# A change to a kernel

A Trainium2 kernel in raw Bass. Each change is traced through the code before it is run; then its result is given, and at the end why.

## The inputs

From the reference program:

~~~python
kernel_name = 'mk_gnn_resnorm_d4_gnn_r8_0f7d98'
~~~

The reference program's inputs, by name, type and shape:

~~~text
x: float32 [6250, 128]
src: int32 [100000]
dst: int32 [100000]
edge_type_8: int32 [100000]
edge_weight: float32 [100000]
node_type_8: int32 [6250]
L0_gnn_weights: float32 [4, 128, 128]
L1_gnn_w_comp_k: float32 [8, 4]
L1_gnn_w_basis_k: float32 [4, 16384]
L1_gnn_w_comp_q: float32 [8, 4]
L1_gnn_w_basis_q: float32 [4, 16384]
L1_gnn_w_comp_v: float32 [8, 4]
L1_gnn_w_basis_v: float32 [4, 16384]
L1_gnn_w_comp_a: float32 [8, 4]
L1_gnn_w_basis_a: float32 [4, 16384]
L1_gnn_relation_pri: float32 [8, 8]
L1_gnn_relation_att: float32 [8, 8, 16, 16]
L1_gnn_relation_msg: float32 [8, 8, 16, 16]
L1_gnn_loop_weight: float32 [128, 128]
L1_gnn_bias: float32 [128]
L2_gnn_W_l: float32 [128, 128]
L2_gnn_W_r: float32 [128, 128]
L2_gnn_att: float32 [4, 32]
L2_gnn_bias: float32 [128]
L3_gnn_Wq: float32 [128, 128]
L3_gnn_bq: float32 [128]
L3_gnn_Wk: float32 [128, 128]
L3_gnn_bk: float32 [128]
L3_gnn_Wv: float32 [128, 128]
L3_gnn_bv: float32 [128]
L3_gnn_Wo: float32 [128, 128]
L3_gnn_bo: float32 [128]
~~~

## The kernel

This version passes the check below. Parts that the changes do not touch are left out, as marked.

~~~python
from contextlib import ExitStack
import concourse.bass as bass
from concourse import mybir
ALU = mybir.AluOpType
ACT = mybir.ActivationFunctionType
AX = mybir.AxisListType
F32 = mybir.dt.float32
BF16 = mybir.dt.bfloat16
I32 = mybir.dt.int32
P = 128
N = 6250
E = 100000
D = 128
# ... lines 14 to 17 left out
BASES = 4
G = 4
SLOTS = 4
EC = -(-E // (P * G * SLOTS)) * G * SLOTS
# ... lines 22 to 24 left out
CH = -(-((E + NBLK * P - 1) // P) // (G * SLOTS)) * G * SLOTS
# ... lines 26 to 44 left out
NBD = NBLK + NBLK % 2
NPD = NBD * P
# ... lines 47 to 50 left out
EPS = 1e-5
# ... lines 52 to 61 left out
def tools(nc, k, ctx, phase):
    def sb(name, shape, dt=F32):
        return ctx.enter_context(nc.sbuf_tensor(f"{phase}_{name}", shape, dt))
    def ps(name, shape, dt=F32):
        return ctx.enter_context(nc.psum_tensor(f"{phase}_{name}", shape, dt))
    def sem(name):
        semaphore = nc.alloc_semaphore(f"{phase}_{name}")
        k.semaphores.append(semaphore)
        return semaphore
# ... lines 71 to 112 left out
        sb, ps, sem = tools(nc, k, ctx, "const")
# ... lines 114 to 133 left out
def load_edges(nc, k, key, fields, rec, keys, fill, prepare, stack=None, shared=None):
    with ExitStack() as own:
        ctx = stack if stack is not None else own
        sb, ps, sem = tools(nc, k, ctx, prepare)
# ... lines 138 to 145 left out
        step = sem("step")
# ... lines 147 to 193 left out
def load_beside(nc, k, key, fields, rec, keys, fill, prepare, stack, shared):
    sb, ps, sem = tools(nc, k, stack, prepare)
# ... lines 196 to 215 left out
    def _(sp):
        sp.wait_ge(padded, 2)
        for field, home in zip([key, *fields], homes):
            sp.dma_start(home[:, 0:EMAIN], field[0:EMAIN * P].rearrange("(p c) -> p c", p=P)).then_inc(loaded, 16)
            sp.dma_start(home[0:rest, EMAIN:EMAIN + 1], field[EMAIN * P:E].rearrange("(p c) -> p c", c=1)).then_inc(loaded, 16)
# ... lines 221 to 227 left out
        for n, home in enumerate(homes):
# ... lines 229 to 231 left out
    _, _, sem = tools(nc, k, None, name)
    step = sem("step")
# ... lines 234 to 244 left out
def histogram(nc, k, keys, counts, name, shared=None):
    with ExitStack() as ctx:
        sb, ps, sem = tools(nc, k, ctx, name)
        batch = 2 * G
        steps = EC // batch // 2
# ... lines 250 to 252 left out
        total = ps("total", [HIS, P])
# ... lines 254 to 256 left out
        measured = sem("measured")
# ... lines 258 to 271 left out
        def _(act):
            for n in range(2 * steps):
                if n >= 2:
                    act.wait_ge(act_hot, n - 1)
                for g in range(own, by_act):
                    c = n * batch + g
                    last = nc.scalar.activation(apart[:, n % 2, g - own, :], k.count[:], ACT.Abs, bias=keys[:, 1, c:c + 1],
                                                scale=-1.0)
                last.then_inc(measured, 1)
                act.wait_ge(summed, n + 1)
                act.wait_ge(measured, n + 1)
                nc.scalar.activation(oh_lo[:, n % 2, own:by_act, :], apart[:, n % 2, :, :], ACT.Relu, bias=1.0,
                                     scale=-1.0).then_inc(act_hot, 1)
        @block.vector
        def _(dve):
            nc.vector.memset(zero[:], 0.0).then_inc(zeroed, 1)
            with dve.Fori(0, steps) as i:
                for b in range(2):
# ... lines 290 to 293 left out
                    mark(nc, oh_lo[:, b, 0:own, :], k.numbers, keys[:, 1, own_part]).then_inc(onehots, 1)
            dve.wait_ge(summed, 2 * steps + 2)
# ... lines 296 to 314 left out
        sb, _, sem = tools(nc, k, stack, name)
# ... lines 316 to 381 left out
def place_edges(nc, k, counts, first_place, o, name, stack, shared):
    sb, ps, sem = tools(nc, k, stack, name)
# ... lines 384 to 429 left out
    def _(dve):
        steps = [0]
        def chain(ins):
            ins.then_inc(d, 1)
            steps[0] += 1
            dve.wait_ge(d, steps[0])
# ... lines 436 to 474 left out
def scatter_edges(nc, k, rec, keys, first_place, table, name):
    with ExitStack() as ctx:
        sb, ps, sem = tools(nc, k, ctx, name)
# ... lines 478 to 557 left out
        def _(dve):
            def hot(n, s):
                here = bass.ds(n * G, G)
                mark(nc, oh_hi[:, s, :, :], k.numbers, keys[:, 0, here])
                mark(nc, oh_lo[:, s, :, :], k.numbers, keys[:, 1, here]).then_inc(onehots, 1)
# ... lines 563 to 601 left out
def read_order(nc, k, table, o, breaks, fields, name, stack=None, shared=None):
    with ExitStack() as own:
        ctx = stack if stack is not None else own
        sb, ps, sem = tools(nc, k, ctx, name)
        half = QT // 2
        lst = sb("lst", [TQ, QT, P * 4])
        before = sb("before", [TQ, QT, 4])
# ... lines 609 to 695 left out
def read_edges(nc, k, table, o, name, stack, banks, shared):
    sb, _, sem = tools(nc, k, stack, name)
# ... lines 698 to 712 left out
    rows = table[LEAD:LEAD + CU * P, :].rearrange("(q p e) f -> p q (e f)", q=QU, e=P)
# ... lines 714 to 718 left out
    def _(sp):
        for h in range(2):
            here = slice(h * here_q, (h + 1) * here_q)
# ... lines 722 to 753 left out
def read_breaks(nc, k, table, o, breaks, name, stack, shared):
    sb, ps, sem = tools(nc, k, stack, name)
# ... lines 756 to 759 left out
    before = sb("before", [TU, QU, 4])
# ... lines 761 to 776 left out
    rows_before = table[LEAD - 1:LEAD - 1 + CU * P, :].rearrange("(q p e) f -> p q e f", q=QU, e=P)[:, :, 0, :]
    @shared.sync
    def _(sp):
        sp.dma_start(lst[:], table[LEAD:LEAD + CU * P, :].rearrange("(q p e) f -> p q (e f)", q=QU, e=P)).then_inc(loaded, 16)
# ... lines 781 to 819 left out
def hop(nc, k, o, table_in, table_out, name, tally=None, rank=None, shared=None, listed=None):
    with ExitStack() as ctx:
        sb, ps, sem = tools(nc, k, ctx, name)
        total = sb("total", [P, NBLK, D])
# ... lines 824 to 836 left out
        pieces = [slice(n * NBLK // 7, (n + 1) * NBLK // 7) for n in range(7)]
# ... lines 838 to 846 left out
        if rank is not None:
            keys, rec, first_place, next_place, places, at_column, groups = rank
# ... lines 849 to 983 left out
        def _(dve):
# ... lines 985 to 990 left out
            def add(n, b):
                blocks = load_blocks(nc, dve.engine, o.block[:, bass.ds(n * G, G)], G)
                dve.wait_ge(summed, n + SLOTS + 1)
                for g in range(G):
                    dve.wait_ge(added, n * G + g + 2 * G - 1)
                    here = (total, odd)[g % 2][:, bass.ds(blocks[g], 1), :]
                    nc.vector.tensor_tensor(here, here, sums[:, b, g:g + 1, :], ALU.add).then_inc(added, 1)
            def rank_hot(r, s):
                here = bass.ds(at_column + r * G, G)
                mark(nc, oh_hi[:, s, :, :], k.numbers, keys[:, 0, here])
                mark(nc, oh_lo[:, s, :, :], k.numbers, keys[:, 1, here]).then_inc(onehots, 1)
# ... lines 1002 to 1035 left out
            def a_round(i, first, ranks):
                for s in range(DEEP):
# ... lines 1038 to 1048 left out
                    if ranks:
# ... lines 1050 to 1052 left out
                        elif not (first and s == 0):
# ... lines 1054 to 1066 left out
        def _(sp):
            home = table_out.rearrange("(b p) f -> p b f", p=P)
# ... lines 1069 to 1071 left out
            for n, here in enumerate(pieces):
                sp.wait_ge(joined, n + 1)
                sp.dma_start(home[:, here, :], total[:, here, :]).then_inc(stored, 16)
            sp.wait_ge(stored, 16 * len(pieces))
    return placed
def scatter_ranked(nc, k, shared, rec, places, table, name, placed):
    sent = [nc.alloc_semaphore(f"{name}_sent{s}") for s in range(SLOTS)]
    k.semaphores.extend(sent)
    @shared.gpsimd
    def _(pool):
        pool.wait_ge(placed, 1)
        for c in range(EC):
            nc.gpsimd.indirect_dma_start(table, bass.IndirectOffsetOnAxis(ap=places[:, c:c + 1], axis=0),
# ... lines 1085 to 1091 stand in the diff
    wch = wg * G
    windows = GROUPS // wg
    lag = wg + 6
    batch = 16 // wg
    rows_by = P if att is None else P + D
    per = wch // strips
    length = per * P
    at = D if values_at is not None else 0
    sums_of = heads * (2 if peaks else 1)
    width = at + sums_of
    hots = lag + 2
    ring = lag + 1 if values_at is not None else RING if ringed else 4
    with ExitStack() as ctx:
        sb, ps, sem = tools(nc, k, ctx, name)
        rows = sb("rows", [P, ring, G, row])
# ... lines 1107 to 1109 left out
        deep = head if att is None else head + 1
# ... lines 1111 to 1164 left out
        crossed = sem("crossed")
        carried = sem("carried")
        came = sem("came")
        topped = sem("topped")
        gapped = sem("gapped")
        turned_back = sem("turned_back")
        lowered = sem("lowered")
        raised = sem("raised")
        factored = sem("factored")
        changed = sem("changed")
# ... lines 1175 to 1181 stand in the diff
        other_sums = own[:].rearrange("p b (x g) f -> p (b x) (g f)", x=2)
        brk_h = o.breaks
        def sums_of_group(m):
            return other_sums if m >= last_own and (m - last_own) % 2 == 0 else sums
        def window(n, r):
            w, rest = divmod(n - r, wg)
            return w if rest == 0 and 0 <= w < windows else None
        @block.sync
        def _(sp):
            for n, here in enumerate((slice(0, batch), slice(batch, windows))):
                count = here.stop - here.start
                for s in range(strips):
# ... lines 1194 to 1207 stand in the diff
                sp.dma_start(tile, home).then_inc(reloaded, 16)
                sp.wait_ge(reloaded, 16)
        @block.gpsimd
        def _(pool):
            for n in range(GU if ringed else GROUPS):
                s = n % ring
                if n >= ring:
                    pool.wait_ge(weighed if at else scored, n - ring + 1 + (NBLK // G if ringed else 0))
                    pool.sem_inc(running, 1)
                for g in range(G):
                    c = n * G + g
                    nc.gpsimd.indirect_dma_start(rows[:, s, g, :], None, table,
                                                 bass.IndirectOffsetOnAxis(ap=index[:, c:c + 1], axis=0),
                                                 ).then_inc(got[s], 16)
        @block.scalar
        def _(act):
            def window_of(t):
                return t // wg, t % wg * G
            for n in range(slots):
# ... lines 1227 to 1242 left out
                if att is not None and 0 <= t < GROUPS:
# ... lines 1244 to 1246 left out
                    nc.scalar.copy(pair[:, t % 2, :, :, head:deep].rearrange("p g h a -> p g (h a)"),
                                   rows[:, t % ring, :, D:D + heads]).then_inc(joined, 1)
                w = window(n, wg + 4)
# ... lines 1250 to 1254 left out
                w = window(n, wg + 5)
# ... lines 1256 to 1260 left out
        def _(pe):
# ... lines 1262 to 1265 left out
            for n in range(slots):
# ... lines 1267 to 1275 left out
                if 0 <= t < GROUPS:
                    b = t % 2
                    blocks = load_blocks(nc, pe.engine, o.block[:, t * G:(t + 1) * G], G)
# ... lines 1279 to 1281 left out
                    if att is not None:
                        pe.wait_ge(got[t % ring], (t // ring + 1) * 16 * G)
                    for g in range(G):
                        last = nc.tensor.matmul(own[:, b, g, :], onehot_t[:, b, g, :], spread[:, bass.ds(blocks[g], 1), :],
                                                start=True, stop=(att is None))
                        if att is not None:
# ... lines 1288 to 1291 left out
                if 0 <= m < GROUPS:
# ... lines 1293 to 1298 left out
                    elif m >= 1:
# ... lines 1300 to 1306 left out
                    else:
                        pe.wait_ge(raised, m // wg + 1)
                    for g in range(G):
                        term = terms[:, m % 2, g, :] if at else weights[:, m // wg % 2, m % wg * G + g, :]
# ... lines 1311 to 1313 left out
                w = window(n, wg + 1)
                if w is not None:
                    pe.wait_ge(scored, (w + 1) * wg)
# ... lines 1317 to 1324 left out
                w = window(n, wg + 2)
# ... lines 1326 to 1333 left out
                w = window(n, wg + 3)
# ... lines 1335 to 1342 left out
                w = window(n, wg + 4)
# ... lines 1344 to 1350 left out
                w = window(n, wg + 6)
# ... lines 1352 to 1356 left out
        def _(dve):
            steps = [0]
            def step(ins):
                steps[0] += 1
                ins.then_inc(d, 1)
            def settled():
                dve.wait_ge(d, steps[0])
# ... lines 1364 to 1373 left out
            def add_sums(m):
# ... lines 1375 to 1380 left out
                if m % wg == 0 and m >= wg:
                    dve.wait_ge(rescaled, m // wg)
                here = total[:, bass.ds(at_block[0], G), :]
                nc.vector.tensor_tensor(here, here, sums_of_group(m)[:, :, 0:width], ALU.add).then_inc(added, 1)
            for n in range(slots + 1):
                first, second, third, fourth = window(n, wg + 2), window(n, wg + 3), window(n, wg + 4), window(n, wg + 5)
# ... lines 1387 to 1394 left out
                if n == 0:
                    if loops is None:
                        nc.vector.memset(total[:], 0.0)
                    if att is not None:
                        nc.vector.tensor_copy(numbers[:, P:P + D], att)
# ... lines 1400 to 1402 left out
                for at_once in (2 * n - 4, 2 * n - 3) if loops is not None and 2 <= n <= 2 + 2 * PIECES else ():
                    left, loop_scores, x, bias = loops
                    piece, part = divmod(at_once, 4)
                    if at_once > 4 * PIECES:
                        continue
                    here = slice(min(piece, PIECES - 1) * PIECE, min(piece + 1, PIECES) * PIECE)
                    mine = left[:, here, 0:D]
                    settled()
                    if piece == PIECES:
                        step(nc.vector.tensor_tensor(x, x, bias.rearrange("p (a f) -> p a f", a=1)
                                                     .to_broadcast([P, NBD, D]), ALU.add))
                    elif part == 0:
                        step(nc.vector.tensor_tensor(mine, mine, spread[:, here, :], ALU.add))
                    elif part == 1:
                        step(nc.vector.scalar_tensor_tensor(out=mine, in0=mine, scalar=0.0,
                                                            in1=numbers[:, P:P + D].rearrange("p (a f) -> p a f", a=1)
                                                            .to_broadcast([P, PIECE, D]), op0=ALU.max, op1=ALU.mult))
                    elif part == 2:
# ... lines 1421 to 1426 left out
                if loops is not None and n == 3 + 2 * PIECES:
                    settled()
                    step(nc.vector.memset(total[:], 0.0))
                w = window(n, wg)
                if w is not None and w % batch == 0:
                    here = slice(w, min(w + batch, windows))
# ... lines 1433 to 1453 left out
                if 0 <= t < GROUPS:
# ... lines 1455 to 1471 left out
                    elif att is None:
                        nc.vector.tensor_tensor(pair[:, b, :, :, :].rearrange("p g h f -> p g (h f)"), own[:, b, :, :],
                                                rows[:, t % ring, :, 0:D], ALU.mult).then_inc(paired, 1)
                    else:
                        nc.vector.scalar_tensor_tensor(out=pair[:, b, :, :, 0:head],
                                                       in0=own[:, b, :, :].rearrange("p g (h f) -> p g h f", h=heads),
                                                       scalar=0.0, in1=att.rearrange("p (a h f) -> p a h f", a=1, h=heads)
                                                       .to_broadcast([P, G, heads, head]),
# ... lines 1480 to 1488 left out
                if 0 <= t < GROUPS:
                    w, c = t // wg, t % wg * G
                    dve.wait_ge(paired, t + 1)
                    if w >= 2 and t % wg == 0:
# ... lines 1493 to 1495 left out
                    if att is not None:
# ... lines 1497 to 1505 left out
                if second is not None:
                    here = slice(1 + second * strips, 1 + (second + 1) * strips)
# ... lines 1508 to 1529 left out
                if fourth is not None:
# ... lines 1531 to 1535 left out
                    if w >= 2:
                        dve.wait_ge(summed, (w - 1) * wg)
                        if at:
                            dve.wait_ge(weighed, (w - 1) * wg)
                            dve.wait_ge(widened, (w - 1) * wg)
                    if peaks:
# ... lines 1542 to 1546 left out
                if at and 0 <= m < GROUPS:
                    w, c = m // wg, m % wg * G
                    held = numbers[:, rows_by + w % 2 * wch * heads:rows_by + (w % 2 + 1) * wch * heads].rearrange(
                        "p (c h) -> p c h", h=heads)
                    if m % wg == 0:
# ... lines 1552 to 1556 left out
                    nc.vector.tensor_tensor(
                        terms[:, m % 2, :, 0:D].rearrange("p g (h f) -> p g h f", h=heads),
                        rows[:, m % ring, :, values_at:values_at + D].rearrange("p g (h f) -> p g h f", h=heads),
                        held[:, c:c + G, :].rearrange("p g (h a) -> p g h a", a=1)
                        .to_broadcast([P, G, heads, head]), ALU.mult).then_inc(weighed, 1)
# ... lines 1562 to 1568 left out
                w = window(n, wg + 6)
                if w is not None and w >= 1:
# ... lines 1571 to 1574 left out
                    if peaks:
# ... lines 1576 to 1581 left out
                w = window(n, wg + 7)
                if w is not None and w >= 1:
                    at_block = load_blocks(nc, dve.engine, o.block[:, w * wch:w * wch + 1], 1)
                    dve.wait_ge(factors_ok, w)
                    dve.wait_ge(added, w * wg)
                    by = small[:, 6 * strips:6 * strips + sums_of]
                    here = total[:, bass.ds(at_block[0], 1), :].rearrange("p a f -> p (a f)")
                    if at:
                        mine = here[:, 0:D].rearrange("p (h f) -> p h f", h=heads)
                        nc.vector.scalar_tensor_tensor(
                            out=mine, in0=by[:, 0:heads].rearrange("p (h a) -> p h a", a=1).to_broadcast([P, heads, head]),
# ... lines 1593 to 1595 left out
def weigh_and_sum(nc, k, o, index, table, spread, total, name):
    heads = 8
    row = 2 * D + heads
    with ExitStack() as ctx:
        sb, ps, sem = tools(nc, k, ctx, name)
# ... lines 1601 to 1630 left out
        def _(act):
            def list_rows(n, s):
                act.wait_ge(weighed, n + 1)
                nc.scalar.copy(ring[:, s, :], index[:, bass.ds(n * G, G)]).then_inc(listed, 1)
# ... lines 1635 to 1666 left out
        def _(pe):
            def spread_own(n, b):
                blocks = load_blocks(nc, pe.engine, o.block[:, bass.ds(n * G, G)], G)
# ... lines 1670 to 1697 left out
        def _(dve):
# ... lines 1699 to 1710 left out
            def a_round(i, first):
                for s in range(SLOTS):
# ... lines 1713 to 1715 left out
                    if adding:
                        blocks = load_blocks(nc, dve.engine, o.block[:, bass.ds(n * G - 2 * G, G)], G)
# ... lines 1718 to 1753 left out
            for n in (GROUPS - 2, GROUPS - 1):
                blocks = load_blocks(nc, dve.engine, o.block[:, n * G:(n + 1) * G], G)
# ... lines 1756 to 1758 left out
PIECE = 10
PIECES = NBD // PIECE
# ... lines 1761 to 1775 left out
def layernorm(nc, k, x, out, name, shared=None):
    with ExitStack() as ctx:
        sb, ps, sem = tools(nc, k, ctx, name)
# ... lines 1779 to 1781 left out
        root = sb("root", [P, NBD])
        scale = sb("scale", [P, NBD])
# ... lines 1784 to 1787 left out
        step = sem("step")
        scaled = sem("scaled")
        stored = sem("stored")
        block = open_block(nc, ctx, shared)
        spread = lambda t, n: t[:, n * PIECE:(n + 1) * PIECE].rearrange("p (b a) -> p b a", a=1).to_broadcast([P, PIECE, D])
        @block.vector
        def _(dve):
            chain = in_steps(dve, step)
            dve.sem_inc(summed, 2)
            for n in range(PIECES):
# ... lines 1798 to 1801 left out
                nc.vector.tensor_tensor(here, here, spread(mean, n), ALU.subtract).then_inc(centred, 1)
# ... lines 1803 to 1806 left out
            dve.wait_ge(summed, PIECES + 2)
            chain(nc.vector.tensor_scalar(var[:], var[:], 1.0 / D, EPS, ALU.mult, ALU.add))
            dve.wait_ge(deviated, 1)
            chain(nc.vector.reciprocal(scale[:], root[:]))
            for n in range(PIECES):
                here = x[:, n * PIECE:(n + 1) * PIECE, :]
                nc.vector.tensor_tensor(here, here, spread(scale, n), ALU.mult).then_inc(scaled, 1)
        @block.scalar
        def _(act):
            for n in range(PIECES):
                act.wait_ge(centred, n + 1)
                act.wait_ge(summed, n + 1)
                nc.scalar.activation(square[:, n % 2, :, :], x[:, n * PIECE:(n + 1) * PIECE, :],
                                     ACT.Square).then_inc(squared, 1)
            act.wait_ge(step, 2 * PIECES + 1)
            nc.scalar.activation(root[:], var[:], ACT.Sqrt).then_inc(deviated, 1)
        if out is not None:
            @block.sync
            def _(sp):
                full = NBLK - 1
                sp.wait_ge(scaled, PIECES)
# ... lines 1828 to 1832 left out
        sb, ps, sem = tools(nc, k, ctx, name)
# ... lines 1834 to 1911 left out
def type_weights(nc, k, node_type, comps, mix, name, shared=None):
    with ExitStack() as ctx:
        sb, ps, sem = tools(nc, k, ctx, name)
# ... lines 1915 to 1918 left out
        part = sb("part", [P, 2, NBD, 4 * BASES])
        step = sem("step")
# ... lines 1921 to 1935 left out
        def _(dve):
# ... lines 1937 to 1941 left out
            for t in range(TYPES):
                chain(nc.vector.tensor_single_scalar(is_type[:, t % 2, :], kind[:], float(t), ALU.is_equal))
                chain(nc.vector.tensor_tensor(
                    part[:, t % 2, :, :],
                    is_type[:, t % 2, :].rearrange("p (b a) -> p b a", a=1).to_broadcast([P, NBD, 4 * BASES]),
                    comp[:, t:t + 1, :].to_broadcast([P, NBD, 4 * BASES]), ALU.mult))
                chain(nc.vector.tensor_tensor(mix[:], mix[:], part[:, t % 2, :, :], ALU.add))
def relation_weights(nc, k, att, msg, pri, att_sb, msg_sb, name, shared=None):
    head = D // HEADS1
    with ExitStack() as ctx:
        sb, ps, sem = tools(nc, k, ctx, name)
# ... lines 1953 to 1957 left out
        def _(dve):
# ... lines 1959 to 1962 left out
            nc.vector.scalar_tensor_tensor(out=a, in0=a, scalar=float(head) ** -0.5,
                                           in1=priority[:].rearrange("p (t a) -> p t a", a=1)
                                           .to_broadcast([P, TYPES * HEADS1, head]), op0=ALU.mult, op1=ALU.mult)
        @block.sync
        def _(sp):
            sp.dma_start(priority[:], row_on_all(pri.rearrange("t h -> (t h)"))).then_inc(loaded, 16)
            sp.wait_ge(cleared, 1)
            for source, out in ((att, att_sb), (msg, msg_sb)):
                for h in range(HEADS1):
                    sp.dma_start(out[h * head:(h + 1) * head, :, h * head:(h + 1) * head],
# ... lines 1973 to 1981 left out
def relation_tables(nc, k, bases, att_sb, msg_sb, mix, queries, table, name, shared=None):
    with ExitStack() as ctx:
        sb, ps, sem = tools(nc, k, ctx, name)
# ... lines 1985 to 1987 left out
        scaled = sb("scaled", [P, 4, D])
# ... lines 1989 to 2010 left out
        def _(sp):
# ... lines 2012 to 2014 left out
            with sp.Fori(0, NBD // 2) as i:
                for b in range(2):
# ... lines 2017 to 2019 left out
                    sp.dma_start(table[:, bass.ds(n * P, P), :].rearrange("t p f -> p t f"),
# ... lines 2021 to 2090 left out
        def _(dve):
# ... lines 2092 to 2096 left out
            def step(n, b, saved):
                for basis in range(BASES):
                    for j, out in enumerate((queries[:, bass.ds(n, 1), :], kv[:, 0:1, :], kv[:, 1:2, :])):
                        part = based[:, j:j + 1, basis, :]
                        by = mix[:, bass.ds(n, 1), j * BASES + basis:j * BASES + basis + 1].rearrange("p a b -> p (a b)")
                        if basis == 0:
# ... lines 2103 to 2105 left out
                            made = nc.vector.tensor_scalar(out, part, by, None, ALU.mult)
                        else:
                            dve.wait_ge(d, n * 12 + (basis - 1) * 3 + j + 1)
                            made = nc.vector.scalar_tensor_tensor(out=out, in0=part, scalar=by, in1=out,
# ... lines 2110 to 2117 left out
def early_weights(nc, k, pairs, rows, att, att_row, linear, name, shared):
    with ExitStack() as ctx:
        sb, ps, sem = tools(nc, k, ctx, name)
        raw = sb("raw", [P, len(pairs), D])
# ... lines 2122 to 2130 left out
        spread = sem("spread")
        @shared.sync
        def _(sp):
            for n, (_, source) in enumerate(pairs):
                sp.dma_start(raw[:, n, :], source).then_inc(loaded, 16)
            sp.dma_start(att_column[:], att.rearrange("h (f a) -> (h f) a", a=1)).then_inc(loaded, 16)
# ... lines 2137 to 2140 left out
        def _(pe):
            pe.wait_ge(loaded, 16 * len(pairs) + 16)
            for n in range(len(pairs)):
                nc.tensor.transpose(turned[:, n // 4, n % 4 * D:(n % 4 + 1) * D], raw[:, n, :], k.ident[:])
            pe.wait_ge(spread, 1)
            nc.tensor.matmul(linear_ps[:, 0:HEADS2], raw[:, 0, :], att_by_head[:], start=True, stop=True).then_inc(turned_ok, 1)
        @shared.vector
        def _(dve):
            nc.vector.tensor_reduce(of_head[:], k.ident[:].rearrange("p (h f) -> p h f", h=HEADS2), AX.X,
                                    ALU.add).then_inc(headed, 1)
            dve.wait_ge(loaded, 16 * len(pairs) + 16)
            dve.wait_ge(headed, 1)
            nc.vector.tensor_scalar(att_by_head[:], of_head[:], att_column[:, 0:1], 0.2, ALU.mult, ALU.mult).then_inc(spread, 1)
# ... lines 2154 to 2157 left out
            for n, (out, _) in enumerate(pairs):
                nc.vector.tensor_copy(out, turned[:, n // 4, n % 4 * D:(n % 4 + 1) * D])
def norm_project(nc, k, w, bias, outputs, stores, name):
    width = w.shape[1]
    pairs = NBD // 2
    per_store = 5
    with ExitStack() as ctx:
        sb, ps, sem = tools(nc, k, ctx, name)
        stats = sb("stats", [P, NBD, 6])
        moments = sb("moments", [P, NBD, 2])
        root = sb("root", [P, NBD])
        scale = sb("scale", [P, NBD])
        shift = sb("shift", [P, NBD])
# ... lines 2171 to 2173 left out
        step = sem("step")
        measured = sem("measured")
        rooted = sem("rooted")
        scaled = sem("scaled")
# ... lines 2178 to 2181 left out
        taken = sem("taken")
        stored = sem("stored")
        block = ctx.enter_context(nc.Block())
        @block.sync
        def _(sp):
            for n in range(pairs // per_store):
                sp.wait_ge(taken, (n + 1) * per_store)
                for tile, table in stores:
                    here = slice(n * 2 * per_store, (n + 1) * 2 * per_store)
                    sp.dma_start(table.rearrange("(b p) f -> p b f", p=P)[:, here, :], tile[:, here, :]).then_inc(stored, 16)
# ... lines 2192 to 2202 stand in the diff
                    last.then_inc(normed, 1)
                if n >= 1:
                    t = n - 1
                    act.wait_ge(turned_ok, t + 1)
                    if t >= 2:
                        act.wait_ge(made, t - 1)
                    nc.scalar.copy(xt[:, t % 2, :, :].rearrange("p j f -> p (j f)"), turned[:, t % 2, 0:2 * P]).then_inc(copied, 1)
        @block.tensor
        def _(pe):
            for n in range(pairs + 1):
                if n < pairs:
# ... lines 2214 to 2217 left out
                        last = nc.tensor.transpose(turned[:, n % 2, j * P:(j + 1) * P], k.x[:, 2 * n + j, :], k.ident[:])
                    last.then_inc(turned_ok, 1)
                if n >= 1:
                    t = n - 1
                    pe.wait_ge(copied, t + 1)
                    if t >= 2:
                        pe.wait_ge(taken, t - 1)
                    for j in range(2):
                        last = nc.tensor.matmul(product[:, t % 2, j, 0:width], xt[:, t % 2, j, :], w, start=True, stop=True)
# ... lines 2227 to 2247 stand in the diff
                    source = product[:, t % 2, :, lo:hi]
                    if bias is None:
                        last = nc.vector.tensor_copy(tile[:, here, :], source)
                    else:
                        row = bias[:, lo:hi].rearrange("p (a f) -> p a f", a=1).to_broadcast([P, 2, hi - lo])
                        if by == 1.0:
                            last = nc.vector.tensor_tensor(tile[:, here, :], source, row, ALU.add)
                        else:
# ... lines 2256 to 2261 stand in the diff
    with ExitStack() as ctx:
        sb, ps, sem = tools(nc, k, ctx, name)
        stats = sb("stats", [P, NBD, 6])
        moments = sb("moments", [P, NBD, 2])
        root = sb("root", [P, NBD])
        scale = sb("scale", [P, NBD])
        shift = sb("shift", [P, NBD])
        xt = sb("xt", [P, 2, 2, P])
        turned = ps("turned", [P, 2, 512])
        product = ps("product", [P, 2, 512])
        step = sem("step")
        measured = sem("measured")
        rooted = sem("rooted")
        scaled = sem("scaled")
# ... lines 2276 to 2293 left out
        def _(act):
            for t in range(pairs):
# ... lines 2296 to 2299 left out
            act.wait_ge(measured, 1)
            nc.scalar.activation(root[:], root[:], ACT.Sqrt).then_inc(rooted, 1)
            act.wait_ge(scaled, 1)
            for j in range(NBD):
                if j % 5 < 3:
                    nc.scalar.activation(k.x[:, j, :], k.x[:, j, :], ACT.Identity, bias=shift[:, j:j + 1],
                                         scale=scale[:, j:j + 1]).then_inc(normed, 1)
        @block.tensor
        def _(pe):
            for n in range(pairs + 1):
                if n < pairs:
# ... lines 2311 to 2325 left out
        def _(dve):
            for t in range(pairs + 1):
                if t < pairs:
# ... lines 2329 to 2332 left out
                if t >= 1:
                    dve.wait_ge(taken, t)
                    for j in (2 * t - 2, 2 * t - 1):
                        last = nc.vector.bn_stats(stats[:, j, :], k.x[:, j, :])
            last.then_inc(step, 1)
            dve.wait_ge(step, 1)
            for j in range(NBD):
                last = nc.vector.bn_aggr(moments[:, j, :], stats[:, j, :])
            last.then_inc(step, 1)
            dve.wait_ge(step, 2)
            nc.vector.tensor_scalar(root[:], moments[:, :, 1], EPS, None, ALU.add).then_inc(measured, 1)
            dve.wait_ge(rooted, 1)
            nc.vector.reciprocal(scale[:], root[:]).then_inc(step, 1)
            dve.wait_ge(step, 3)
            nc.vector.scalar_tensor_tensor(out=shift[:], in0=moments[:, :, 0], scalar=-1.0, in1=scale[:], op0=ALU.mult,
                                           op1=ALU.mult).then_inc(scaled, 1)
            dve.wait_ge(scaled, 1)
            for j in range(NBD):
                if j % 5 >= 3:
                    nc.vector.tensor_scalar(k.x[:, j, :], k.x[:, j, :], scale[:, j:j + 1], shift[:, j:j + 1], ALU.mult,
                                            ALU.add).then_inc(normed_too, 1)
def relation_output(nc, k, total, base, loop_w, bias, mix, name):
    pairs = NBD // 2
    with ExitStack() as ctx:
        sb, ps, sem = tools(nc, k, ctx, name)
# ... lines 2358 to 2369 left out
        step = sem("step")
# ... lines 2371 to 2384 left out
        def _(act):
# ... lines 2386 to 2400 left out
            with act.Fori(0, pairs // 2) as i:
                a_pair(i * 2, 0)
                a_pair(i * 2 + 1, 1)
            a_pair(pairs - 1, 0, True)
        @block.tensor
        def _(pe):
# ... lines 2407 to 2426 left out
            with pe.Fori(0, pairs // 2) as i:
                a_pair(i * 2, 0)
                a_pair(i * 2 + 1, 1)
            a_pair(pairs - 1, 0, True)
        @block.vector
        def _(dve):
# ... lines 2433 to 2435 left out
            chain(nc.vector.reciprocal(den, den))
            for n in range(NBLK):
                part = total[:, n, 0:D].rearrange("p (h f) -> p h f", h=HEADS1)
                over = total[:, n, D:D + HEADS1].rearrange("p (h a) -> p h a", a=1).to_broadcast([P, HEADS1, D // HEADS1])
                nc.vector.tensor_tensor(part, part, over, ALU.mult).then_inc(
# ... lines 2441 to 2443 left out
            steps = 1 + 2 * BASES
            def a_pair(n, b):
# ... lines 2446 to 2452 left out
                for basis in range(BASES):
                    for j in range(2):
                        if basis > 0 or j == 0:
                            dve.wait_ge(d, n * steps + max(1, 2 * basis + j))
# ... lines 2457 to 2459 left out
                dve.wait_ge(d, n * steps + steps)
# ... lines 2461 to 2463 left out
            with dve.Fori(0, pairs // 2) as i:
                a_pair(i * 2, 0)
                a_pair(i * 2 + 1, 1)
            a_pair(pairs - 1, 0)
def attention_output(nc, k, total, loops, left_table, name):
    with ExitStack() as ctx:
        sb, ps, sem = tools(nc, k, ctx, name)
# ... lines 2471 to 2478 left out
        step = sem("step")
        block = ctx.enter_context(nc.Block())
        head = D // HEADS2
# ... lines 2482 to 2489 left out
        def _(dve):
            chain = in_steps(dve, step)
            edge_sum = total[:, 0:NBLK, D:D + HEADS2]
            own = loops[:, 0:NBLK, :]
            sums = total[:, 0:NBLK, 0:D].rearrange("p b (h f) -> p b h f", h=HEADS2)
            alone = left[:].rearrange("p b (h f) -> p b h f", h=HEADS2)
            def across(n):
                return parts[:, n, :, :].rearrange("p b (h a) -> p b h a", a=1).to_broadcast([P, NBLK, HEADS2, head])
# ... lines 2498 to 2506 left out
            chain(nc.vector.reciprocal(den[:], den[:]))
# ... lines 2508 to 2515 left out
def scale_row(nc, k, row, by, name):
    with ExitStack() as ctx:
        block = ctx.enter_context(nc.Block())
        @block.vector
        def _(dve):
            nc.vector.tensor_scalar(row, row, by, None, ALU.mult)
def log_sums(nc, k, total, table, bias, name):
    with ExitStack() as ctx:
        sb, ps, sem = tools(nc, k, ctx, name)
# ... lines 2525 to 2543 left out
        def _(sp):
            sp.wait_ge(made, 1)
            sp.dma_start(table[0:NP, 2 * D:2 * D + HEADS3].rearrange("(b p) f -> p b f", p=P), rows[:]).then_inc(stored, 16)
# ... lines 2547 to 2549 left out
        sb, ps, sem = tools(nc, k, ctx, name)
# ... lines 2551 to 2566 left out
def swap_in(nc, k, queries, x_home, shared, name):
    with ExitStack() as ctx:
        sb, ps, sem = tools(nc, k, ctx, name)
# ... lines 2570 to 2575 left out
        def _(dve):
            dve.wait_ge(stored, 16)
            nc.vector.tensor_copy(k.x[:], queries[:])
def graph_network(nc, a, out):
    k = Shared()
    k.semaphores = []
    with ExitStack() as ctx:
        def sb(name, shape, dt=F32):
            return ctx.enter_context(nc.sbuf_tensor(f"k_{name}", shape, dt))
# ... lines 2585 to 2614 left out
        key_table = dram("key_table", [NPD, D])
        row_table = dram("row_table", [NPD, 2 * D + HEADS3])
        unblocked = ExitStack()
        with ExitStack() as sort:
# ... lines 2619 to 2623 left out
            rec = sort.enter_context(nc.sbuf_tensor("rec", [P, EC, 4], F32))
            places = sort.enter_context(nc.sbuf_tensor("dst_places", [P, EC], I32))
# ... lines 2626 to 2628 left out
            with ExitStack() as unsorted:
                keys = unsorted.enter_context(nc.sbuf_tensor("keys", [P, 2, CH], F32))
                counts = unsorted.enter_context(nc.sbuf_tensor("counts", [HIS, P], F32))
                with ExitStack() as by_source:
                    with ExitStack() as scatter:
# ... lines 2634 to 2637 left out
                        first_place = scatter.enter_context(nc.sbuf_tensor("src_first_place", [HIS, P], F32))
                        with ExitStack() as both:
                            shared = both.enter_context(nc.Block())
                            place_edges(nc, k, counts, first_place, by_src, "src_base", both, shared)
                            load_beside(nc, k, a["dst"], [a["src"], a["edge_type_8"]], rec, keys, by_dst.sorted, "dst_load",
                                        both, shared)
                        scatter_edges(nc, k, src_rec, src_keys, first_place, by_src.sorted, "src_scatter")
                    with ExitStack() as read:
# ... lines 2646 to 2649 left out
                        split_keys(nc, k, keys, "dst_keys", shared)
                        hop(nc, k, by_src, a["x"], hops[0][0:NP, :], "hop0", (keys, counts), None, shared, listed)
                first_place = unsorted.enter_context(nc.sbuf_tensor("dst_first_place", [HIS, P], F32))
                next_place = unsorted.enter_context(nc.sbuf_tensor("dst_next_place", [P, HIS], F32))
                free_semaphores(nc, k)
                first_half = 100
                with ExitStack() as second:
# ... lines 2657 to 2659 left out
                    hop(nc, k, by_src, hops[0][0:NP, :], hops[1][0:NP, :], "hop1", None,
                        (keys, rec, first_place, next_place, places, 0, first_half), shared)
# ... lines 2662 to 2664 left out
                placed = hop(nc, k, by_src, hops[1][0:NP, :], hops[2][0:NP, :], "hop2", None,
                             (keys, rec, next_place, next_place, places, first_half * G, EC // G - first_half), shared)
# ... lines 2667 to 2669 left out
            with unblocked as dense:
                def tmp(name, shape, dt=F32):
                    return dense.enter_context(nc.sbuf_tensor(f"l1_{name}", shape, dt))
                att_sb = tmp("att", [P, TYPES, D])
                msg_sb = tmp("msg", [P, TYPES, D])
                queries = tmp("queries", [P, NBD, D])
# ... lines 2676 to 2693 left out
                relation_tables(nc, k, [a[f"L1_gnn_w_basis_{p}"] for p in "qkv"], att_sb, msg_sb, mix, queries,
                                related, "l1_tables", shared)
                meet(nc, k, shared, "tables_done")
                swap_in(nc, k, queries, x_home, shared, "l1_swap")
# ... lines 2698 to 2701 left out
        with ExitStack() as layer:
            total = layer.enter_context(nc.sbuf_tensor("l1_total", [P, NBLK - 1 + G, D + HEADS1], F32))
            softmax_pass(nc, k, by_dst, by_dst.typed, related.rearrange("t n f -> (t n) f"), 2 * D, D // HEADS1, D,
# ... lines 2705 to 2709 left out
        with ExitStack() as layer:
            def tmp(name, shape, dt=F32):
                return layer.enter_context(nc.sbuf_tensor(f"l2_{name}", shape, dt))
# ... lines 2713 to 2717 left out
            softmax_pass(nc, k, by_dst, by_dst.other, left_table, D + HEADS2, D // HEADS2, 0, right, att_row[:], True, total,
# ... lines 2719 to 2721 left out
        with ExitStack() as layer:
            def tmp(name, shape, dt=F32):
                return layer.enter_context(nc.sbuf_tensor(f"l3_{name}", shape, dt))
            keys = tmp("keys", [P, NBD, D])
            with ExitStack() as softmax:
                total = softmax.enter_context(nc.sbuf_tensor("l3_softmax_sums", [P, NBLK - 1 + G, 2 * HEADS3], F32))
                queries = softmax.enter_context(nc.sbuf_tensor("l3_queries", [P, NBD, D], F32))
                with ExitStack() as projected:
                    pairs = projected.enter_context(nc.sbuf_tensor("l3_keys_values", [P, NBD, 2 * D], F32))
# ... lines 2731 to 2740 stand in the diff
            weigh_and_sum(nc, k, by_dst, by_dst.other, row_table[0:NP, :], keys, total, "l3_weigh")
            project_norm(nc, k, total, w3[:, 3 * D:4 * D], out, "l3_out")
def kernel(**inputs):
    import numpy as _np
    import concourse.bacc as _bacc
    from concourse import mybir as _mybir
    from concourse.bass_utils import run_bass_kernel_spmd as _run
    nc = _bacc.Bacc("TRN2", target_bir_lowering=False, num_devices=1)
    arrays, handles = {}, {}
# ... lines 2750 to 2758 left out
~~~

## The check

Each version is built for the chip and then run in the instruction-level simulator with its race detector on. The run must end, and the outputs must be finite and agree with the reference within bounds. A version can fail by a data race, a semaphore race, a deadlock, NaN or inf, wrong values, a read of memory that it has not written, or a refusal by the build. The simulator fills memory that was never written with NaN and refuses most reads of bytes that still belong to an earlier tile.

## Change 1, to the kernel above

~~~diff
--- before.py
+++ after.py
@@ -1085,7 +1085,7 @@
                                          rec[:, c, :], None).then_inc(sent[c % SLOTS], 16)
         for s in range(SLOTS):
             pool.wait_ge(sent[s], 16 * (EC // SLOTS))
-def softmax_pass(nc, k, o, index, table, row, head, values_at, spread, att, peaks, total, reload, loops, wg, name, preload=None,
+def softmax_pass(nc, k, o, index, table, row, head, values_at, spread, att, peaks, total, reload, loops, wg, name, beside=(),
                  ringed=False):
     heads = D // head
     strips = P // heads
@@ -1175,7 +1175,7 @@
         factors_ok = sem("factors_ok")
         rescaled = sem("rescaled")
         reloaded = sem("reloaded")
-        preloaded = sem("preloaded")
+        kept = sem("kept")
         block = ctx.enter_context(nc.Block())
         slots = GROUPS + lag + 2
         last_own = GROUPS + 1 - lag
@@ -1194,14 +1194,13 @@
                     sp.dma_start(brk[s * heads:(s + 1) * heads, here, :],
                                  brk_h[s * length:s * length + NSLOT].rearrange("(a w l) -> a w l", a=1, l=wch * P)
                                  [:, here, 0:length + 1].to_broadcast([heads, count, length + 1])).then_inc(loaded[n], 16)
-            if preload is not None:
-                tile, home = preload
-                sp.dma_start(tile[:], home).then_inc(preloaded, 16)
+            for tile, home, inward in beside:
+                sp.dma_start(*((tile, home) if inward else (home, tile))).then_inc(kept, 16)
             for n in range(GU if ringed else 0):
                 sp.wait_ge(got[n % RING], (n // RING + 1) * 16 * G)
                 sp.sem_inc(landed, 1)
-            if preload is not None:
-                sp.wait_ge(preloaded, 16)
+            if beside:
+                sp.wait_ge(kept, 16 * len(beside))
             if reload is not None:
                 tile, home = reload
                 sp.wait_ge(scored, GROUPS)
@@ -2192,11 +2191,17 @@
             sp.wait_ge(stored, 16 * len(stores) * (pairs // per_store))
         @block.scalar
         def _(act):
-            act.wait_ge(measured, 1)
-            nc.scalar.activation(root[:], root[:], ACT.Sqrt).then_inc(rooted, 1)
-            act.wait_ge(scaled, 1)
+            def take_root(piece):
+                here = slice(piece * PIECE, (piece + 1) * PIECE)
+                act.wait_ge(measured, piece + 1)
+                nc.scalar.activation(root[:, here], root[:, here], ACT.Sqrt).then_inc(rooted, 1)
+            take_root(0)
             for n in range(pairs + 1):
                 if n < pairs:
+                    if 2 * n % PIECE == 0:
+                        if 2 * n // PIECE + 1 < PIECES:
+                            take_root(2 * n // PIECE + 1)
+                        act.wait_ge(scaled, 2 * n // PIECE + 1)
                     for j in (2 * n, 2 * n + 1):
                         last = nc.scalar.activation(k.x[:, j, :], k.x[:, j, :], ACT.Identity, bias=shift[:, j:j + 1],
                                                     scale=scale[:, j:j + 1])
@@ -2227,21 +2232,30 @@
                     last.then_inc(made, 1)
         @block.vector
         def _(dve):
-            for j in range(NBD):
-                last = nc.vector.bn_stats(stats[:, j, :], k.x[:, j, :])
-            last.then_inc(step, 1)
-            dve.wait_ge(step, 1)
-            for j in range(NBD):
-                last = nc.vector.bn_aggr(moments[:, j, :], stats[:, j, :])
-            last.then_inc(step, 1)
-            dve.wait_ge(step, 2)
-            nc.vector.tensor_scalar(root[:], moments[:, :, 1], EPS, None, ALU.add).then_inc(measured, 1)
-            dve.wait_ge(rooted, 1)
-            nc.vector.reciprocal(scale[:], root[:]).then_inc(step, 1)
-            dve.wait_ge(step, 3)
-            nc.vector.scalar_tensor_tensor(out=shift[:], in0=moments[:, :, 0], scalar=-1.0, in1=scale[:], op0=ALU.mult,
-                                           op1=ALU.mult).then_inc(scaled, 1)
-            for t in range(pairs):
+            steps = [0]
+            def counted(ins):
+                ins.then_inc(step, 1)
+                steps[0] += 1
+            def gather_stats(blocks):
+                for j in blocks:
+                    last = nc.vector.bn_stats(stats[:, j, :], k.x[:, j, :])
+                counted(last)
+            def measure(piece):
+                here = slice(piece * PIECE, (piece + 1) * PIECE)
+                dve.wait_ge(step, steps[0])
+                for j in range(piece * PIECE, (piece + 1) * PIECE):
+                    last = nc.vector.bn_aggr(moments[:, j, :], stats[:, j, :])
+                counted(last)
+                dve.wait_ge(step, steps[0])
+                nc.vector.tensor_scalar(root[:, here], moments[:, here, 1], EPS, None, ALU.add).then_inc(measured, 1)
+            def finish(piece):
+                here = slice(piece * PIECE, (piece + 1) * PIECE)
+                dve.wait_ge(rooted, piece + 1)
+                counted(nc.vector.reciprocal(scale[:, here], root[:, here]))
+                dve.wait_ge(step, steps[0])
+                nc.vector.scalar_tensor_tensor(out=shift[:, here], in0=moments[:, here, 0], scalar=-1.0, in1=scale[:, here],
+                                               op0=ALU.mult, op1=ALU.mult).then_inc(scaled, 1)
+            def evict(t):
                 dve.wait_ge(made, t + 1)
                 here = slice(2 * t, 2 * t + 2)
                 for lo, hi, tile, by in outputs:
@@ -2256,6 +2270,22 @@
                             last = nc.vector.scalar_tensor_tensor(out=tile[:, here, :], in0=source, scalar=by, in1=row,
                                                                   op0=ALU.mult, op1=ALU.add)
                 last.then_inc(taken, 1)
+            gather_stats(range(0, PIECE))
+            measure(0)
+            gather_stats(range(PIECE, 2 * PIECE))
+            finish(0)
+            measure(1)
+            gather_stats(range(2 * PIECE, 2 * PIECE + 2))
+            finish(1)
+            for t in range(pairs):
+                evict(t)
+                piece, part = 2 + (t + 1) // 7, (t + 1) % 7
+                if piece < PIECES and part < 5:
+                    gather_stats(range(piece * PIECE + 2 * part, piece * PIECE + 2 * part + 2))
+                elif piece < PIECES and part == 5:
+                    measure(piece)
+                elif piece < PIECES:
+                    finish(piece)
 def project_norm(nc, k, source, w, out, name):
     pairs = NBD // 2
     full = NBLK - 1
@@ -2731,10 +2761,10 @@
                     scale_row(nc, k, bias3[:, 2 * D:3 * D], float(D // HEADS3) ** -0.5, "l3_scale")
                     norm_project(nc, k, w3[:, 0:3 * D], bias3, [(0, 2 * D, pairs, 1.0),
                                                                 (2 * D, 3 * D, queries, float(D // HEADS3) ** -0.5)],
-                                 [(pairs[:, :, 0:D], key_table), (queries, row_table[:, 0:D]),
-                                  (pairs[:, :, D:2 * D], row_table[:, D:2 * D])], "l3_project")
+                                 [(pairs[:, :, 0:D], key_table), (pairs[:, :, D:2 * D], row_table[:, D:2 * D])], "l3_project")
                 softmax_pass(nc, k, by_src, by_src.gather, key_table, D, D // HEADS3, None, queries, None, True, total,
-                             None, None, 8, "l3_pass", (keys, key_table.rearrange("(b p) f -> p b f", p=P)), True)
+                             None, None, 8, "l3_pass", [(queries[:], row_table[:, 0:D].rearrange("(b p) f -> p b f", p=P), False),
+                                                 (keys[:], key_table.rearrange("(b p) f -> p b f", p=P), True)], True)
                 log_sums(nc, k, total, row_table, bias3[:, 3 * D:4 * D], "l3_rows")
             free_semaphores(nc, k)
             total = tmp("total", [P, NBD, D])
~~~

### Trace

1. Hunks in order.
   - `softmax_pass` signature: `preload=None` becomes `beside=()`.
   - Semaphore `preloaded` becomes `kept`; the count of semaphores is unchanged.
   - Sync queue of `softmax_pass`: one DMA per `beside` entry, in either direction, on `kept`, with a final wait of `16 * len(beside)`.
   - `norm_project`, scalar: one Sqrt over `root` becomes `take_root(piece)` on ten columns. The scalar queue uses `measured`, `rooted` and `scaled`, which now count per piece.
   - `norm_project`, vector: `stats`, `moments`, `root`, `scale` and `shift` are worked per piece. `step` is counted in `steps[0]`. The eviction becomes `evict(t)`.
   - New vector schedule: three opening gathers, two measures and two finishes, then a loop of `evict(t)` with at most one piece task after each.
   - Call site: the store of `queries` moves from `norm_project` to `softmax_pass`, beside the load of `keys`.

2. `beside` DMAs. The two entries are `(queries[:], row_table..., False)` and `(keys[:], key_table..., True)`. The False entry expands to `dma_start(home, tile)`, a store; the True entry to `dma_start(tile, home)`, a load. Could `kept` be met early by a mix of the two completions? The only printed wait is for 32, the sum of both, and the Trainium skill says the full increment means the data has landed. `queries` is `[P, NBD, D]`, and the row_table view is `(b p) f -> p b f` over 6400 rows, so b is 50 and the shapes agree. The store reads `queries` while the pass also takes it as `spread`; reads against reads of this SBUF tile need no order. The wait for 32 sits in this block ahead of `log_sums`, which closes that line.

3. Opening of the vector queue. `gather_stats(0..9)` makes step 1. `measure(0)` waits 1, aggregates (step 2), waits 2, and writes `root[:, 0:10]` with `measured` 1. `gather_stats(10..19)` makes step 3. `finish(0)` waits `rooted` 1, reciprocal makes step 4, wait 4, then `shift` with `scaled` 1. `measure(1)` waits 4, aggregates (step 5), waits 5, and raises `measured` to 2. `gather_stats(20, 21)` makes step 6. `finish(1)` waits `rooted` 2, reciprocal makes step 7, and `scaled` becomes 2.

4. Opening of the scalar queue. `take_root(0)` waits `measured` 1 and gives `rooted` 1. At n=0, `2 * n % PIECE == 0` holds, so `take_root(1)` waits `measured` 2, and then `act.wait_ge(scaled, 1)` follows. Can this stall against step 3? `measured` 2 needs `finish(0)`, which needs only `rooted` 1, already given. `finish(1)` then receives `rooted` 2. The opening runs through.

5. Are the statistics read before the scalar engine overwrites `k.x` in place? Blocks 0 to 9 are gathered before `measured` 1, and they are normalised only after `scaled` 1. For block 20, the scalar writes would come behind `scaled` 3, which follows the gather of piece 2. In-place writes and gathers touch different blocks otherwise. `root` columns written by `measure(1)` are not those read by `finish(0)`. The `scaled` waits guard this hazard.

6. Loop of the vector queue, with `piece, part = 2 + (t + 1) // 7, (t + 1) % 7`.
   - t=0: evict(0), piece 2 part 1, gather 22, 23.
   - t=1, 2, 3: parts 2, 3, 4, gathers 24 to 29.
   - t=4: evict(4), part 5, `measure(2)`, which raises `measured` to 3.
   - t=5: evict(5), part 6, `finish(2)`, which raises `scaled` to 3.
   - t=6: piece 3 part 0, gather 30, 31; t=11 measures piece 3, t=12 finishes it.
   - t=13: piece 4 part 0; t=18 measures piece 4, t=19 finishes it.
   Every block from 20 to 49 is gathered exactly once, so coverage is complete.

7. Does the scalar queue ask for `measured` 3 sooner than the vector queue can supply it? Scalar iterations n=1 to 4 normalise pairs 1 to 4 and copy t=0 to 3 with `.then_inc(copied, 1)`. After n=4, `copied` is 4. At n=5, `2 * 5 % 10 == 0` and `2 * 5 // 10 + 1 = 2 < PIECES`, so the queue runs `take_root(2)`, whose first line is `act.wait_ge(measured, 3)`. Only after it come the wait for `scaled` 2, the normalisation of blocks 10 and 11, and `if n >= 1:` with the copy for t=4.

8. What must happen before `measured` 3? By step 6, `measure(2)` stands after `evict(4)`, which opens with `dve.wait_ge(made, t + 1)`, that is `made` 5. On the tensor queue, `made` rises once per t through `last.then_inc(made, 1)` inside `if n >= 1`, behind `pe.wait_ge(copied, t + 1)`. For t=4 that wait is `copied` 5.

9. `copied` 5 is given only by the scalar copy of t=4, in scalar iteration n=5, behind `take_root(2)` on the same queue. The cycle is therefore: scalar waits `measured` 3; the vector `measure(2)` waits behind `evict(4)` for `made` 5; the tensor queue waits `copied` 5; that comes from the scalar queue after its own wait. Each queue's waits are met in program order, so none can step over.

10. Can an extra increment open the cycle? `measured` is raised only in `measure`, twice so far. `made` reaches 4 with t=3. The scalar and vector bodies are printed in full apart from nothing that feeds `measured`. The tensor lines 2214 to 2217 lie in the transpose branch and are not shown, but the printed `copied` wait for t=4 alone holds `made` at 4. In the old code, `measured`, `rooted` and `scaled` were all settled before any eviction, so no such cycle existed.

11. Would the sizes change this? n=5 depends only on `PIECE = 10`, and `PIECES` above 2 holds for 50 blocks. The stall also does not depend on timing: the slowest or fastest engine still ends with `measured` 2, `copied` 4, `made` 4.

12. The legality of the new operands: slices of ten fp32 columns in SBUF on scalar and vector engines, same start partition, no new PSUM access. Space is untouched by the diff, since no tensor is added.

13. Weighing. The DMA changes, the order of `k.x` against its statistics, and the coverage of pieces all hold. The wait cycle of steps 7 to 9 is certain on every schedule and is met in the first `norm_project` call, at the second piece boundary, before any softmax pass that follows it. The forecast is a deadlock among the scalar, vector and tensor queues.

Verdict before the run: it deadlocks (chance of passing: 3 in 100).

### Result

The version deadlocked.

~~~text
DeadlockException: Deadlock detected!
simulate(): machine quiescent with 20 timeline(s) still parked — deadlock:
  core 0 I-57032: parked on SemWait { wait: SyncWait { sync_type: semaphore, id: 108, ant_name: Some("l2_project_taken"), wait_mode: sem_ge_imm, wait_value: Some(5), wait_reg: None }, receive_overhead_ns: 0 }
  core 0 I-57070: parked on SemWait { wait: SyncWait { sync_type: semaphore, id: 101, ant_name: Some("l2_project_measured"), wait_mode: sem_ge_imm, wait_value: Some(3), wait_reg: None }, receive_overhead_ns: 8 }
  core 0 I-57217: parked on SemWait { wait: SyncWait { sync_type: semaphore, id: 104, ant_name: Some("l2_project_normed"), wait_mode: sem_ge_imm, wait_value: Some(6), wait_reg: None }, receive_overhead_ns: 12 }
  core 0 I-57459: parked on SemWait { wait: SyncWait { sync_type: semaphore, id: 107, ant_name: Some("l2_project_made"), wait_mode: sem_ge_imm, wait_value: Some(5), wait_reg: None }, receive_overhead_ns: 7 }
[cut]
~~~

## Trying a fix

Steps 7 to 9 found it: `l2_project_measured` 3 is scalar's wait, `l2_project_made` 5 is vector's. Tensor is parked earlier, on `l2_project_normed` 6. Later roots stall likewise, and so does `scaled` 5 at n=20 behind `evict(19)`. Both schedules must shift.

~~~diff
--- before.py
+++ after.py
@@ -2199,7 +2199,9 @@
             for n in range(pairs + 1):
                 if n < pairs:
+                    if n == 0:
+                        take_root(1)
+                    elif n % 7 == 5:
+                        take_root(2 + n // 7)
                     if 2 * n % PIECE == 0:
-                        if 2 * n // PIECE + 1 < PIECES:
-                            take_root(2 * n // PIECE + 1)
                         act.wait_ge(scaled, 2 * n // PIECE + 1)
                     for j in (2 * n, 2 * n + 1):
@@ -2276,9 +2278,9 @@
             finish(0)
             measure(1)
-            gather_stats(range(2 * PIECE, 2 * PIECE + 2))
+            gather_stats(range(2 * PIECE, 2 * PIECE + 4))
             finish(1)
             for t in range(pairs):
                 evict(t)
-                piece, part = 2 + (t + 1) // 7, (t + 1) % 7
+                piece, part = 2 + (t + 2) // 7, (t + 2) % 7
                 if piece < PIECES and part < 5:
                     gather_stats(range(piece * PIECE + 2 * part, piece * PIECE + 2 * part + 2))
~~~

Roots 2, 3 and 4 are taken at n=5, 12 and 19; their measures follow `evict` 3, 10 and 17, which need scalar iterations only to 4, 11 and 18. Finishes follow `evict` 4, 11 and 18, before `scaled` is asked at n=10, 15 and 20. Blocks 20 to 23 are gathered in the opening, so coverage stays whole. The left-out tensor waits and the `beside` transfers, not yet reached by the run, are the remaining risk, and a small one. Chance of passing: 90 in 100.

The patched version passed the check.

The pass confirms that the two schedules together clear the cycle; the patched version was not run on a chip. It cures the fault and keeps the work by pieces. "Both schedules must shift" is too strong: by the printed lines, all of piece 2's gathers and `measure(2)` in the opening, with `(t + 6)` in the loop, would serve the old roots, though that was not run. No hunk was tested alone. The tensor wait for `normed` lies in left-out lines.

## Why change 1 failed

The rule, taken from the code: a queue's wait must not depend on an increment placed later on that queue. Before the change `measured`, `rooted` and `scaled` were complete before any eviction. The same rule covers the asking of `scaled`: `finish(4)` behind `evict(19)` needs scalar iteration 20, which asks for `scaled` 5 first.

A chip would likely hang as well (not run): the debugging page of the Trainium skill names an unsatisfiable set of semaphore waits as a usual cause of hangs.

The trace in hindsight. The forecast was right. Steps 7 and 8 decided it: `take_root(2)` before the copy of t=4, and `measure(2)` behind `evict(4)`.

Step 9 is false in "the tensor queue waits `copied` 5". The message has it parked at `normed` 6; both increments come from scalar iteration 5, so the cycle stands. Step 8 placed only the `copied` wait on that path; the `normed` wait stands in left-out lines, which step 10 noted as unseen.

Step 6 placed `finish(4)` at t=19, but no step compared it with the wait for `scaled` 5 at n=20, a second cycle that no run reached.

Recounted and correct: `step` 1 to 7, the gathers of blocks 20 to 49, `measured` 2, `copied` 4, `made` 4. The result settles that the openings of steps 3 and 4 run through. The patched version keeps the `beside` DMAs of step 2 and passes with them.

To carry over. When statistics are split into pieces and interleaved with a pipeline over three queues, compare at every piece boundary the iteration where the consumer waits with the eviction that precedes the producer, and check that this eviction needs only increments that the consumer's queue makes before that wait.
